# A change to a kernel

A Trainium2 kernel in raw Bass. Each change is traced through the code before it is run; then its result is given, and at the end why.

## The inputs

From the reference program:

~~~python
kernel_name = 'mk_xattn_ffn_d1_seqx_r4_f8a158'
~~~

The reference program's inputs, by name, type and shape:

~~~text
x: float32 [16, 112, 512]
ctx_2048: float32 [16, 375, 512]
mask_BxS2_bk0: bool [16, 375]
L0_ffn_gate_weight: float32 [64, 512]
L0_ffn_gate_up_proj: float32 [64, 384, 512]
L0_ffn_down_proj: float32 [64, 512, 192]
L0_ffn_similarity: float32 [64, 64]
~~~

## The kernel

This version passes the check below. Parts that the changes do not touch are left out, as marked.

~~~python
from contextlib import ExitStack
import concourse.bass as bass
from concourse import mybir
ALU = mybir.AluOpType
ACT = mybir.ActivationFunctionType
AX = mybir.AxisListType.X
F32 = mybir.dt.float32
F32R = mybir.dt.float32r
BF16 = mybir.dt.bfloat16
I32 = mybir.dt.int32
U32 = mybir.dt.uint32
U8 = mybir.dt.uint8
P = 128
B, T, D = 16, 112, 512
# ... lines 15 to 17 left out
DK = D // P
E, TOPK, SELK = 64, 8, 4
THRESH = 0.5
F = 192
FR = F - P
# ... lines 23 to 34 stand in the diff
OVER_STEPS = TOK // OVER
SIZES = [(2, 3, 128), (8, 3, 112), (7, 3, 96), (17, 2, 128), (16, 2, 112), (12, 2, 96), (1, 2, 80)]
RANKED = [(nt, m) for n, nt, m in SIZES for _ in range(n)]
STATIC = len(RANKED)
CAP_STEPS = []
_first = 0
for _i, (_n, _nt, _m) in enumerate(SIZES):
    _first += _n
    _next = SIZES[_i + 1][1] * SIZES[_i + 1][2] if _i + 1 < len(SIZES) else 0
    CAP_STEPS.append((_first, _nt * _m - _next))
# ... lines 45 to 51 stand in the diff
assert STATIC == E - 1
EPS = 1e-5
SCALE = float(D) ** -0.5
NEG = 1e30
LOW_KEY = -87.33
class At:
# ... lines 58 to 60 left out
        self.four, self.turn4 = n % 4, n // 4
    def on(self, ring):
        return self.n % ring
    def nth(self, ring):
        return self.n // ring
    def __sub__(self, lag):
        return At(self.n - lag)
class Unit:
    def __init__(self, n, g=None):
        self.loop = g is not None
        self.slot = n
        self.nt, self.m = RANKED[n] if n < STATIC else (1, OVER)
        self.rows = self.nt * self.m
        self.n = n if g is None else g + n
        self.t0 = TILES_BEFORE[n] if g is None else g + TILES_BEFORE[n]
        self.tile = TILES_BEFORE[n]
    def on(self, ring):
        return self.slot % ring
    def turn(self, ring):
        return self.n // ring if not self.loop else self.n - self.slot + self.slot // ring
    def turn_of_tile(self, ring, t):
        earlier = sum(1 for v in range(self.slot) if v % ring == self.slot % ring and RANKED[v][0] > t)
        return earlier if not self.loop else self.n - self.slot + earlier
    def sums(self):
        return self.slot % 2
    def landed(self, back):
        upto = max(self.slot - back + 1, 0)
        tiles = sum(nt for v, (nt, m) in enumerate(RANKED[:upto]) if v % 2 == (self.slot - back) % 2)
        return tiles * 16
    def landed_before(self):
        tiles = sum(nt for v, (nt, m) in enumerate(RANKED[:self.slot]) if v % 2 == self.slot % 2)
        return tiles * 16 if not self.loop else (self.n - self.slot + tiles) * 16
    def units_freed(self, ring):
        return self.n if self.loop else max(self.n - ring + 1, 0)
# ... lines 95 to 103 stand in the diff
        def two(name, shape, dt=F32):
            return [sb(f"{name}{i}", shape, dt) for i in range(2)]
        early = ExitStack()
        def sb1(name, shape, dt=F32):
            return early.enter_context(nc.sbuf_tensor(name, shape, dt))
        def two1(name, shape, dt=F32):
            return [sb1(f"{name}{i}", shape, dt) for i in range(2)]
        def rstd_tiles(name):
            return {k: early.enter_context(nc.sbuf_tensor(f"rstd_{name}_{k}", [T, 1], F32)) for k in ("var", "log", "rough", "square", "half", "exact")}
        def sem(name):
            return stack.enter_context(nc.semaphore(name))
        def sems(name, n):
            return [sem(f"{name}{i}") for i in range(n)]
        def sem2(name):
            return [sem(f"{name}{i}") for i in range(2)]
        bank = [stack.enter_context(nc.psum_tensor(f"bank{i}", [P, 512], F32)) for i in range(8)]
        ident = sb("ident", [P, P])
# ... lines 121 to 126 left out
        col_i = sb("col_i", [P, MAX_OVER], I32)
        col = sb("col", [P, MAX_OVER])
        part_of = sb("part_of", [2, 1]); from_last = sb("from_last", [2, E]); list_base = sb("list_base", [2, E], BF16)
        spread_to = sb("spread_to", [T, P])
        turn_of = sb("turn_of", [T, P - T, ENTERS])
        column_is = sb("column_is", [T, ENTERS])
        cap_is = sb("cap_is", [E, len(SIZES)])
        cap = sb("cap", [E, 1])
        over_thr = sb("over_thr", [E, OVER_STEPS])
# ... lines 136 to 150 stand in the diff
        cp = sb("cp", [E, 1]); tot = sb("tot", [E, 1]); sec = sb("sec", [E, 1])
        rep = sb("rep", [E, 1]); repl = sb("repl", [E, 1]); diff = sb("diff", [E, 1])
        ahead = sb("ahead", [E, E]); own_key = sb("own_key", [E, 1]); all_keys = sb("all_keys", [E, E])
        rank = sb("rank", [E, 1]); perm = sb("perm", [E, E])
        of_expert = sb("of_expert", [E, 4]); of_rank = sb("of_rank", [E, 4])
        over_is = sb("over_is", [E, OVER_STEPS]); nover = sb("nover", [E, 1]); nover_b = sb("nover_b", [E, 16], BF16)
# ... lines 157 to 172 stand in the diff
        mask_s = [sb1(f"mask_s{i}", [T, M], U8) for i in range(MASKS)]
        st_a = sb1("st_a", [T, 6]); mv_a = sb1("mv_a", [T, 2]); rstd_a = rstd_tiles("a")
        xn = two1("xn", [T, D])
        xnT = two1("xnT", [P, DK, T])
        madd = two1("madd", [T, M])
        shift_a = sb1("shift_a", [T, 1]); shift_c = sb1("shift_c", [T, 1])
# ... lines 179 to 185 left out
        xn2T = two1("xn2T", [P, DK, T])
        lmax = sb1("lmax", [T, 1])
        key = two1("key", [T, E + NSENT])
        key8 = sb1("key8", [T, TOPK])
        key4 = sb1("key4", [T, TOPK])
        rest = sb1("rest", [T, 2, E + NSENT])
        mk = two1("mk", [T, 2, E], BF16)
        run = two1("run", [T, 2, E], BF16)
        eall = two1("eall", [T, E])
# ... lines 195 to 204 stand in the diff
        h = sb("h", [P, 2, WIDE])
        hh = two("hh", [P, 2, WIDE], F32R)
        hl = two("hl", [P, 2, WIDE], F32R)
        ys = two("ys", [P, 3, D])
        const_pool = sem("const_pool"); const_dve = sem("const_dve"); const_in = sem("const_in")
# ... lines 210 to 216 stand in the diff
        xn2T_ps = sem("xn2T_ps"); logit_ps = sem("logit_ps"); place_ps = sem("place_ps"); spread_ps = sem("spread_ps")
        xnT_sb = sem("xnT_sb"); probs_sb = sem("probs_sb"); pT_sb = sem("pT_sb"); xn2T_sb = sem("xn2T_sb")
        exps_sb = sem("exps_sb"); rough_a = sem("rough_a"); rough_c = sem("rough_c")
        tabled = [sem(f"tabled{i}") for i in range(4)]
        plan_ps = sem("plan_ps"); c_plan = sem("c_plan")
        w1_in = [sem(f"w1_in{i}") for i in range(RAW1)]; w2_in = sem2("w2_in")
        list_in = [sem(f"list_in{i}") for i in range(LISTS)]
        gathered = [[sem(f"gathered{i}_{t}") for t in range(3)] for i in range(XGS)]; scattered = sem2("scattered"); cleared_sum = sem("cleared_sum"); merged = sem("merged"); kept = sem("kept")
# ... lines 225 to 233 stand in the diff
                eng.sem_inc(spacer, 1)
        def wait(eng, s, value):
            if not isinstance(value, int) or value > 0:
                eng.wait_ge(s, value)
        class Chain:
            count = 0
            def __init__(self, eng, s, told, n):
                self.eng, self.s, self.told, self.base, self.c = eng, s, told, n * told, 0
            def link(self, ins, tell=False, alone=False):
                if tell:
                    self.c += 1
                    ins.then_inc(self.s, 1)
                    yield
                    if self.c < self.told:
                        (split_wait if alone else wait)(self.eng, self.s, self.base + self.c)
                else:
                    Chain.count += 1
                    mine = Chain.count
                    ins.then_inc(linked, 1)
                    yield
                    self.eng.wait_ge(linked, mine)
            def done(self):
# ... lines 256 to 270 left out
        def batches(slot, *stages):
            for lag, stage in stages:
                b = slot - lag
                if 0 <= b.n < B:
                    stage(b)
# ... lines 276 to 278 left out
        def y_bank(u, t):
            return bank[5 + (u.tile + t) % 3]
# ... lines 281 to 285 left out
        def early_stage(do, n, *args):
            if 0 <= n <= STATIC:
                do(Unit(n), *args)
        def overs_of(eng):
            eng.wait_ge(c_plan, PLAN)
            return eng.value_load(prow[0:1, NOVERS:NOVERS + 1], min_val=1, max_val=MAX_OVER - 1)
        def over_loop(eng, late, early):
            overs = overs_of(eng)
            with eng.Fori(0, overs) as g:
                late(Unit(STATIC, g))
                early(Unit(STATIC, g + 1))
            return overs
        block = stack.enter_context(nc.Block())
# ... lines 299 to 305 stand in the diff
            def load_mask(b):
                wait(sp, madd_s, b.n - MASKS + 1)
# ... lines 308 to 314 left out
            def store(b):
                sp.wait_ge(c_resid, b.n * RESID + 1)
# ... lines 317 to 337 stand in the diff
                if s.n in CLEAR_AT:
                    for i in range(CLEAR_AT.index(s.n) * ROWS // P // len(CLEAR_AT), (CLEAR_AT.index(s.n) + 1) * ROWS // P // len(CLEAR_AT)):
                        clear_sum(i)
                batches(s, (-3, load_x), (-3, load_mask), (-2, load_ctxT), (-1, load_ctx))
                if s.n == -1:
                    sp.dma_start(gw_s[:], gwT).then_inc(const_in, 16)
# ... lines 344 to 350 stand in the diff
                at = bass.ds(u.n - STATIC + 2 * E + MAX_OVER, 1) if u.loop else (
                    slice(E + u.n, E + u.n + 1) if u.n < STATIC else slice(2 * E + MAX_OVER, 2 * E + MAX_OVER + 1))
# ... lines 353 to 359 stand in the diff
                if u.slot < STATIC:
                    at = sp.value_load(prow[0:1, u.n:u.n + 1], min_val=0, max_val=E - 1) * LIST
                else:
# ... lines 363 to 369 stand in the diff
                for i in range(W1_PARTS):
                    part = slice(i * W1_PART, (i + 1) * W1_PART)
                    sp.dma_start(raw1[u.on(RAW1)][:, part], w1[bass.ds(e, 1), :, part].rearrange("a p f -> (a p) f")
                                 ).then_inc(w1_in[u.on(RAW1)], 16)
            def load_w2(u):
                split_wait(sp, w2l_s, u.units_freed(2))
                e = weights_of(u)
                sp.dma_start(raw2[u.on(2)][:, 0, :], w2a[bass.ds(e, 1)].rearrange("a p f -> (a p) f")).then_inc(w2_in[u.on(2)], 16)
                sp.dma_start(raw2[u.on(2)][0:FR, 1, :], w2b[bass.ds(e, 1)].rearrange("a p f -> (a p) f")).then_inc(w2_in[u.on(2)], 16)
# ... lines 379 to 381 left out
            for i in range(4):
                sp.wait_ge(tabled[i], B // 4 * ENTERS * 16)
# ... lines 384 to 387 left out
            for r in range(STATIC):
                if r + 4 == STATIC:
                    sp.wait_ge(c_plan, PLAN)
# ... lines 391 to 400 left out
            split_wait(sp, scattered[1], (overs + SUM_TILES[1]) * 16)
            sp.wait_ge(merged, 16)
            split_wait(sp, list_in[LAST.on(LISTS)], (overs + LAST.turn(LISTS) + 1) * 16)
            split_wait(sp, w1_in[LAST.on(RAW1)], (overs + LAST.turn(RAW1) + 1) * 16 * W1_PARTS)
            split_wait(sp, w2_in[LAST.on(2)], (overs + LAST.turn(2) + 1) * 32)
            split_wait(sp, gathered[LAST.on(XGS)][0], (overs + LAST.turn_of_tile(XGS, 0) + 1) * 16)
        @block.gpsimd
        def _(pool):
            nc.gpsimd.memset(ident[:], 0.0).then_inc(cleared, 1)
            pool.wait_ge(cleared, 1)
# ... lines 411 to 423 stand in the diff
                                    pattern=[[1, E]], channel_multiplier=-1).then_inc(const_pool, 1)
            nc.gpsimd.memset(ones_b[:], 1.0).then_inc(const_pool, 1)
            nc.gpsimd.memset(minus[:], -1.0).then_inc(const_pool, 1)
            nc.gpsimd.memset(ones_f[:], 1.0).then_inc(const_pool, 1)
            nc.gpsimd.iota(col_i[:], [[1, MAX_OVER]], base=0, channel_multiplier=0).then_inc(const_pool, 1)
            nc.gpsimd.iota(row_i[:], [[0, 1]], base=0, channel_multiplier=1).then_inc(const_pool, 1)
            nc.gpsimd.affine_select(out=spread_to[:], in_=spread_to[:], compare_op=ALU.is_ge, fill=0.0, base=T * ENTERS,
                                    pattern=[[-ENTERS, P]], channel_multiplier=1).then_inc(cleared, 1)
# ... lines 432 to 445 stand in the diff
            for p in range(2):
                nc.gpsimd.memset(pr[p][:, M:MP], 0.0).then_inc(const_pool, 1)
            for i in range(NSENT):
# ... lines 449 to 509 stand in the diff
            overs = overs_of(pool)
            with pool.Fori(0, overs) as g:
# ... lines 512 to 518 stand in the diff
        @block.vector
        def _(dve):
            v = nc.vector
            def norm(b):
                ch = Chain(dve, c_norm, NORM, b.n)
                dve.wait_ge(x_in[b.on(XS)], (b.nth(XS) + 1) * 16)
# ... lines 525 to 542 left out
            def score(b):
# ... lines 544 to 547 left out
                wait(dve, c_resid, (b.n - 1) * RESID)
# ... lines 549 to 551 left out
            def resid(b):
# ... lines 553 to 557 left out
                wait(dve, x1_out[b.on(STORED)], b.nth(STORED) * 16)
                wait(dve, xn2_s, b.n - STORED + 1)
# ... lines 560 to 571 left out
            def top(b):
# ... lines 573 to 583 left out
                wait(dve, c_place, (b.n - 1) * PLACE)
                yield from ch.link(v.tensor_scalar(mk[b.par][:], rest[:, :, 0:E], 4.5, None, ALU.is_gt))
                wait(dve, place_ps, b.n)
                yield from ch.link(v.tensor_tensor(run[1 - b.par][:], run[b.par][:], mk[b.par][:], ALU.add), tell=True)
                ch.done()
            def place_entries(b):
                ch = Chain(dve, c_place, PLACE, b.n)
                dve.wait_ge(exps_sb, b.n + 1)
                yield from ch.link(v.reciprocal(einv[:], esum[b.par][:]))
                yield from ch.link(v.scalar_tensor_tensor(pm[:], eall[b.par][:], einv[:], mk[b.par][:, 1, :], ALU.mult, ALU.mult))
# ... lines 594 to 613 stand in the diff
                dve.wait_ge(const_in, 32)
                v.tensor_copy(col[:], col_i[:]).then_inc(const_dve, 1)
                v.tensor_copy(row[:], row_i[:]).then_inc(const_dve, 1)
                v.tensor_scalar(not_ident[:], ident[0:E, 0:E], -1.0, 1.0, ALU.mult, ALU.add).then_inc(const_dve, 1)
                v.tensor_reduce(column_is[:], turn_of[:].rearrange("t p c -> t c p"), AX, ALU.add).then_inc(const_dve, 1)
                dve.wait_ge(const_dve, 4)
                v.tensor_scalar(part_of[:], row[0:2], float(LIST_PARTS[1] - LIST_PARTS[0]), float(LIST_PARTS[0]), ALU.mult, ALU.add).then_inc(const_dve, 1)
                v.tensor_scalar(from_last[:], col[0:2, 0:E], -1.0, float(E), ALU.mult, ALU.add).then_inc(const_dve, 1)
                v.tensor_scalar(over_row[:], col[0:1, :], float(OVER), None, ALU.mult).then_inc(const_dve, 1)
                v.tensor_copy(of_expert[:, 0:1], row[0:E]).then_inc(const_dve, 1)
                v.tensor_tensor(simd[:], sim_s[:], not_ident[:], ALU.mult).then_inc(const_dve, 1)
                for i, (end, step) in enumerate(CAP_STEPS):
                    v.tensor_scalar(cap_is[:, i:i + 1], row[0:E], float(end), float(step), ALU.is_lt, ALU.mult).then_inc(const_dve, 1)
                dve.wait_ge(const_dve, 9 + len(CAP_STEPS))
                v.tensor_tensor(sime[:], simd[:], ident[0:E, 0:E], ALU.add).then_inc(const_dve, 1)
                v.tensor_reduce(cap[:], cap_is[:], AX, ALU.add).then_inc(const_dve, 1)
                v.tensor_scalar(list_base[:], from_last[:], part_of[:], None, ALU.mult).then_inc(const_dve, 1)
                dve.wait_ge(const_dve, 12 + len(CAP_STEPS))
                v.tensor_scalar(over_thr[:], col[0:E, 0:OVER_STEPS], float(OVER), cap[:], ALU.mult, ALU.add).then_inc(const_dve, 1)
                dve.wait_ge(const_dve, DVE_CONSTS)
            def slot(s):
# ... lines 635 to 643 left out
            plan_row = bank[1]
# ... lines 645 to 678 left out
            def over_rows():
                yield from ch.link(v.tensor_copy(cum[:], bank[0][0:E, 208:209]))
                yield from ch.link(v.tensor_tensor(before_[:], cum[:], nover[:], ALU.subtract))
                yield from ch.link(v.scalar_tensor_tensor(entry[:], of_rank[:, 0:1], float(LIST), cap[:], ALU.mult, ALU.add))
                yield from ch.link(v.tensor_scalar(begun[:], col[0:E, :], before_[:], None, ALU.is_ge))
                yield from ch.link(v.scalar_tensor_tensor(owns[:], col[0:E, :], cum[:], begun[:], ALU.is_lt, ALU.mult))
                yield from ch.link(v.scalar_tensor_tensor(first[:], before_[:], -float(OVER), entry[:], ALU.mult, ALU.add))
                yield from ch.link(v.tensor_scalar(of_rank[:, 3:4], first[:], -float(PAD_LIST), None, ALU.add), tell=True)
            def over_row_values():
                yield from ch.link(v.tensor_scalar(prow[:, NOVERS:NOVERS + 1], bank[0][0:1, 224:225], 1.0, None, ALU.max))
# ... lines 689 to 696 stand in the diff
            turns(static_rows())
            turns(overs())
# ... lines 699 to 702 left out
            ch.done()
            def h_gate(u):
                W = u.rows
                dve.wait_ge(silu_s, u.n * 2 + 1)
                dve.wait_ge(gu_ps, u.n * 3 + 2)
                wait(dve, hh_s, u.n)
                wait(dve, hl_s, u.n)
                v.tensor_tensor(h[:, 0, 0:W], sg[:, 0, 0:W], bank[1][:, 0:W], ALU.mult).then_inc(h_s, 1)
            def h_rest(u):
# ... lines 712 to 714 left out
                v.tensor_tensor(h[0:FR, 1, 0:W], sg[0:FR, 1, 0:W], bank[2][FR:P, 0:W], ALU.mult).then_inc(h_s, 1)
                v.tensor_tensor(h[FR:P, 1, 0:W], sg[0:FR, 1, 0:W], bank[2][FR:P, 0:W], ALU.mult).then_inc(h_s, 1)
            def h_low(u):
                W = u.rows
                dve.wait_ge(h_s, u.n * 3 + 3)
                dve.wait_ge(hh_s, u.n + 1)
                wait(dve, y_ps, u.tiles_freed(2))
                v.tensor_tensor(hl[u.on(2)][:, :, 0:W], h[:, :, 0:W], hh[u.on(2)][:, :, 0:W].bitcast(F32),
                                ALU.subtract).then_inc(hl_s, 1)
            def x_low(u, ts):
                wait(dve, gu_ps, u.units_freed(2) * 3)
# ... lines 726 to 731 left out
            def w1_low(u):
                dve.wait_ge(w1h_s, u.n + 1)
                wait(dve, gu_ps, u.units_freed(2) * 3)
                v.tensor_tensor(w1l[u.on(2)][:].rearrange("p c f -> p (c f)"), raw1[u.on(RAW1)][:],
                                w1h[u.on(2)][:].rearrange("p c f -> p (c f)").bitcast(F32), ALU.subtract).then_inc(w1l_s, 1)
            def w2_low(u):
                dve.wait_ge(w2h_s, u.n + 1)
                wait(dve, y_ps, u.tiles_freed(2))
# ... lines 740 to 763 left out
        def _(act):
# ... lines 765 to 769 left out
            def copy_xn2T(b):
                act.wait_ge(xn2T_ps, b.n + 1)
                wait(act, logit_ps, b.n - 1)
                a.copy(xn2T[b.par][:], bank[4][:, 0:DK * T].rearrange("p (c t) -> p c t", c=DK)).then_inc(xn2T_sb, 1)
            def exps(b):
                act.wait_ge(c_top, b.n * TOP + 1)
                wait(act, c_place, (b.n - 1) * PLACE)
                a.activation(eall[b.par][:], key[b.par][:, 0:E], ACT.Exp, accum_out=esum[b.par][:]).then_inc(exps_sb, 1)
            def mask_add(b):
                act.wait_ge(mask_in[b.on(MASKS)], (b.nth(MASKS) + 1) * 16)
                wait(act, c_score, (b.n - 1) * SCORE)
                a.activation(madd[b.par][:], mask_s[b.on(MASKS)][:], ACT.Copy, scale=NEG, bias=-NEG).then_inc(madd_s, 1)
            def norm_x(b):
                act.wait_ge(c_normed, (b.n + 1) * NORMED)
                wait(act, xnT_ps, b.n - 1)
                a.activation(xn[b.par][:], xa[b.on(XS)][:], ACT.Identity, bias=shift_a[:], scale=rstd_a["exact"][:]).then_inc(xn_s, 1)
            def norm_x1(b):
                act.wait_ge(c_renorm, (b.n + 1) * RENORM)
                wait(act, xn2T_ps, b.n - STORED + 1)
                wait(act, xn2_out[b.on(STORED)], b.nth(STORED) * 16)
                a.activation(xn2[b.on(STORED)][:], x1[b.on(STORED)][:], ACT.Identity, bias=shift_c[:], scale=rstd_c["exact"][:]).then_inc(xn2_s, 1)
            def exp_scores(b):
                act.wait_ge(c_score, (b.n + 1) * SCORE)
                wait(act, c_resid, (b.n - 1) * RESID)
# ... lines 794 to 796 left out
            def copy_xnT(b):
                act.wait_ge(xnT_ps, b.n + 1)
                wait(act, score_ps, b.n - 1)
                a.copy(xnT[b.par][:], bank[0][:, 0:DK * T].rearrange("p (c t) -> p c t", c=DK)).then_inc(xnT_sb, 1)
            def rough(s, c, links, r):
                def stage(b):
# ... lines 803 to 805 left out
                    a.activation(r["rough"][:], r["log"][:], ACT.Exp, scale=-0.5).then_inc(s, 1)
# ... lines 807 to 817 left out
            def silu_rest(u):
                W = u.rows
                act.wait_ge(gu_ps, u.n * 3 + 3)
                a.activation(sg[0:FR, 1, 0:W], bank[2][0:FR, 0:W], ACT.Silu).then_inc(silu_s, 1)
            def h_high(u):
                W = u.rows
                act.wait_ge(h_s, u.n * 3 + 3)
# ... lines 825 to 836 stand in the diff
                    if t < u.nt:
                        act.wait_ge(xT_ps, u.t0 + t + 1)
                        a.copy(xh[u.on(2)][:, :, t * u.m:(t + 1) * u.m], turned(u, t)).then_inc(xh_s, 1)
            def w1_high(u):
                act.wait_ge(w1_in[u.on(RAW1)], (u.turn(RAW1) + 1) * 16 * W1_PARTS)
                wait(act, gu_ps, u.units_freed(2) * 3)
                a.copy(w1h[u.on(2)][:].rearrange("p c f -> p (c f)"), raw1[u.on(RAW1)][:]).then_inc(w1h_s, 1)
            def w2_high(u):
                act.wait_ge(w2_in[u.on(2)], (u.turn(2) + 1) * 32)
                wait(act, y_ps, u.tiles_freed(2))
# ... lines 847 to 872 left out
        def _(pe):
            pe.wait_ge(const_pool, 1)
# ... lines 875 to 886 left out
            def scores(b):
                pe.wait_ge(ctxT_in[b.on(CTXS)], (b.nth(CTXS) + 1) * 16)
                pe.wait_ge(xnT_sb, b.n + 1)
                wait(pe, c_score, b.n * SCORE)
# ... lines 891 to 894 left out
            def readout(b):
                pe.wait_ge(ctx_in[b.on(CTXS)], (b.nth(CTXS) + 1) * 16)
                pe.wait_ge(pT_sb, b.n + 1)
                wait(pe, c_resid, b.n * RESID)
# ... lines 899 to 902 left out
            def logits(b):
                pe.wait_ge(xn2T_sb, b.n + 1)
                wait(pe, c_top, b.n * TOP)
                for c in range(DK):
                    mm = pe.matmul(bank[5][0:T, 0:E], xn2T[b.par][:, c, :], gw_s[:, c, :],
                                   start=(c == 0), stop=(c == DK - 1))
                mm.then_inc(logit_ps, 1)
            def places(b):
                pe.wait_ge(c_top, (b.n + 1) * TOP)
                wait(pe, c_place, b.n * PLACE)
                pe.matmul(bank[6][0:T, 0:E], ones_b[0:2, 0:T], list_base[:], start=True, stop=False)
                pe.matmul(bank[6][0:T, 0:E], tri[:], mk[b.par][:, 1, :], start=False, stop=False)
                mm = pe.matmul(bank[6][0:T, 0:E], minus[:], run[b.par][:, 1, :], start=False, stop=True)
                mm.then_inc(place_ps, 1)
# ... lines 917 to 924 stand in the diff
                for c in range(DK):
                    mm = pe.transpose(bank[0][:, c * T:(c + 1) * T], xn[b.par][:, c * P:(c + 1) * P], ident[0:T, 0:T])
                mm.then_inc(xnT_ps, 1)
            def slot(s):
                if s.n == 1:
                    pe.wait_ge(const_pool, CONSTS)
# ... lines 931 to 937 left out
            pe.wait_ge(c_top, B * TOP)
# ... lines 939 to 942 left out
            pe.wait_ge(c_plan, 1)
# ... lines 944 to 946 left out
            pe.wait_ge(c_plan, 3)
            pe.matmul(bank[0][0:E, 208:224], tri_incl[:], nover_b[:], start=True, stop=True)
            pe.matmul(bank[0][0:1, 224:240], nover_b[:, 0:1], ones_b[0:E, 0:16], start=True, stop=True).then_inc(plan_ps, 1)
# ... lines 950 to 956 stand in the diff
                for t in ts:
                    if t < u.nt:
                        pe.wait_ge(gathered[u.on(XGS)][t], (u.turn_of_tile(XGS, t) + 1) * 16)
                        wait(pe, xl_s, freed_before(u, t, 2))
                        for c in range(DK):
                            mm = pe.transpose(turned(u, t)[:, c, :], xg[u.on(XGS)][0:u.m, t, c * P:(c + 1) * P],
                                              ident[0:u.m, 0:u.m])
                        mm.then_inc(xT_ps, 1)
            def gate_up(u, m):
# ... lines 966 to 968 left out
                pe.wait_ge(xl_s, u.t0 + u.nt)
# ... lines 970 to 980 left out
            def down(u):
                b = u.on(2)
                pe.wait_ge(hl_s, u.n + 1)
                pe.wait_ge(w2l_s, u.n + 1)
                for t in range(u.nt):
                    wait(pe, ys_s, freed_before(u, t, 3))
# ... lines 987 to 1001 left out
            down(Unit(STATIC - 1))
            def late(u):
                for m in range(3):
                    gate_up(u, m)
                down(u)
# ... lines 1007 to 1014 stand in the diff
    import concourse.bacc as bacc
    from concourse.bass_utils import run_bass_kernel_spmd
    ctx = np.pad(np.asarray(ctx_2048), ((0, 0), (0, MP - M), (0, 0)))
    ctxT = ctx.transpose(0, 2, 1).reshape(B, DK, P, MP).transpose(0, 2, 1, 3)
    ctx = ctx.reshape(B, MK, MC, D).transpose(0, 2, 1, 3)
    gwT = np.asarray(L0_ffn_gate_weight).T.reshape(DK, P, E).transpose(1, 0, 2)
    gu = np.asarray(L0_ffn_gate_up_proj)
    gate, up = gu[:, :F], gu[:, F:]
# ... lines 1023 to 1032 left out
    args = [nc.dram_tensor(k, a.shape, mybir.dt.from_np(a.dtype), kind="ExternalInput").ap() for k, a in data.items()]
    args.append(nc.dram_tensor("out_rows", (ROWS, D), F32, kind="ExternalOutput").ap())
    program(nc, *args)
    rows = run_bass_kernel_spmd(nc, [data], core_ids=[0]).results[0]["out_rows"]
    return rows[:TOK].reshape(B, T, D)
~~~

## The check

Each version is built for the chip and then run in the instruction-level simulator with its race detector on. The run must end, and the outputs must be finite and agree with the reference within bounds. A version can fail by a data race, a semaphore race, a deadlock, NaN or inf, wrong values, a read of memory that it has not written, or a refusal by the build. The simulator fills memory that was never written with NaN and refuses most reads of bytes that still belong to an earlier tile.

## Change 1, to the kernel above

~~~diff
--- before.py
+++ after.py
@@ -23,12 +23,13 @@
 TOK = B * T
 LIST_PARTS = (2048, 192)
 LIST = sum(LIST_PARTS)
-FILLED = 2048
+LINE = 16
+BLANKS = 80
+NEAR = 560
 PADS = 512
 OVER = 128
 PAD_LIST = E * LIST
 ROWS = TOK + PADS
-ROW = D + E
 ENTERS = T * TOPK // P
 NSENT = TOPK - SELK
 MAX_OVER = 128
@@ -45,7 +46,7 @@
 TILES_BEFORE = [sum(nt for nt, m in RANKED[:u]) for u in range(STATIC + 1)]
 SUM_TILES = [sum(nt for nt, m in RANKED[i::2]) for i in range(2)]
 WIDE = max(nt * m for nt, m in RANKED)
-RAW1, LISTS, WTS, XGS = 3, 8, 4, 3
+RAW1, LISTS, XGS = 3, 8, 3
 W1_PARTS = 3
 W1_PART = DK * 2 * F // W1_PARTS
 XS, CTXS, MASKS, STORED = 6, 3, 4, 3
@@ -95,9 +96,9 @@
     def tiles_freed(self, ring):
         return self.t0 if self.loop else TILES_BEFORE[max(self.n - ring + 1, 0)]
 def program(nc, x, ctx, ctxT, mask, gwT, w1, w2a, w2b, sim, out):
-    table = nc.dram_tensor("list_table", (PAD_LIST + PADS, 1), I32, kind="Internal").ap()
+    table = nc.dram_tensor("list_table", (PAD_LIST + PADS, LINE), I32, kind="Internal").ap()
     second = nc.dram_tensor("second_sum", (ROWS, D), F32, kind="Internal").ap()
-    normed = nc.dram_tensor("normed_tokens", (ROWS, ROW), F32, kind="Internal").ap()
+    normed = nc.dram_tensor("normed_tokens", (ROWS, D), F32, kind="Internal").ap()
     with ExitStack() as stack:
         def sb(name, shape, dt=F32):
             return stack.enter_context(nc.sbuf_tensor(name, shape, dt))
@@ -136,15 +137,14 @@
         over_row = sb("over_row", [1, MAX_OVER])
         row_i = sb("row_i", [P, 1], I32)
         row = sb("row", [P, 1])
-        zeros = sb("zeros", [P, ROW])
-        blank = sb("blank", [E, PADS], I32)
+        zeros = sb("zeros", [P, D])
+        blank = sb("blank", [E, BLANKS, LINE], I32)
         sim_s = sb("sim_s", [E, E])
         gw_s = sb("gw_s", [P, DK, E])
         x1 = [sb(f"x1_{i}", [T, D]) for i in range(STORED)]
         xn2 = [sb(f"xn2_{i}", [T, D]) for i in range(STORED)]
-        wd = [sb(f"wd{i}", [T, E]) for i in range(STORED)]
         slot8 = [sb(f"slot8_{i}", [P, ENTERS], I32) for i in range(4)]
-        token = [sb(f"token_{i}", [P, ENTERS], I32) for i in range(4)]
+        token = [sb(f"token_{i}", [P, ENTERS, LINE], I32) for i in range(4)]
         prim = sb("prim", [E, E]); pen = sb("pen", [E, E]); simd = sb("simd", [E, E])
         sime = sb("sime", [E, E]); cand = sb("cand", [E, E]); candm = sb("candm", [E, E])
         best = sb("best", [E, 8]); bidx = sb("bidx", [E, 8], U32); bidxf = sb("bidxf", [E, 1])
@@ -157,16 +157,15 @@
         cum = sb("cum", [E, 1]); before_ = sb("before_", [E, 1]); begun = sb("begun", [E, MAX_OVER])
         owns = sb("owns", [E, MAX_OVER]); entry = sb("entry", [E, 1]); first = sb("first", [E, 1])
         over_at = sb("over_at", [1, MAX_OVER])
-        prow = sb("prow", [1, 2 * E + 3 * MAX_OVER + 1], I32)
+        prow = sb("prow", [1, 2 * E + 2 * MAX_OVER + 1], I32)
         raw1 = [sb(f"raw1_{i}", [P, DK * 2 * F]) for i in range(RAW1)]
         raw2 = two("raw2_", [P, 2, D])
         w1h = two("w1h", [P, DK, 2 * F], F32R)
         w1l = two("w1l", [P, DK, 2 * F], F32R)
         w2h = two("w2h", [P, 2, D], F32R)
         w2l = two("w2l", [P, D], F32R)
-        lists = [sb(f"list{i}", [P, 3], I32) for i in range(LISTS)]
-        over_list = sb("over_list", [P, 1], I32)
-        wt = [sb(f"wt{i}", [P, 3]) for i in range(WTS)]
+        lists = [sb(f"list{i}", [P, 3, LINE], I32) for i in range(LISTS)]
+        over_list = sb("over_list", [P, 1], I32); over_wt = sb("over_wt", [P, 1])
         xa = [sb1(f"x_in{i}", [T, D]) for i in range(XS)]
         ctxT_s = [sb1(f"ctxT_s{i}", [P, DK, MP]) for i in range(CTXS)]
         ctx_s = [sb1(f"ctx_s{i}", [MC, MK, D]) for i in range(CTXS)]
@@ -195,10 +194,10 @@
         esum = two1("esum", [T, 1])
         einv = sb1("einv", [T, 1]); pm = sb1("pm", [T, E]); s8 = sb1("s8", [T, 1])
         s8c = sb1("s8c", [T, 1]); s8i = sb1("s8i", [T, 1])
-        placed = sb1("placed", [T, E]); placed8 = sb1("placed8", [T, TOPK])
-        last8 = sb1("last8", [T, ENTERS])
+        placed = sb1("placed", [T, E]); of_entry = sb1("of_entry", [T, TOPK, E]); w8 = sb1("w8", [T, TOPK])
+        entry8 = sb1("entry8", [T, 2, TOPK]); last8 = sb1("last8", [T, 2, ENTERS])
         early.close()
-        xg = [sb(f"xg{i}", [P, 3, ROW]) for i in range(XGS)]
+        xg = [sb(f"xg{i}", [P, 3, D]) for i in range(XGS)]
         xh = two("xh", [P, DK, WIDE], F32R)
         xl = two("xl", [P, DK, WIDE], F32R)
         sg = sb("sg", [P, 2, WIDE])
@@ -210,7 +209,7 @@
         filled = sem("filled")
         x_in = sems("x_in", XS); ctxT_in = sems("ctxT_in", CTXS); ctx_in = sems("ctx_in", CTXS)
         mask_in = sems("mask_in", MASKS)
-        x1_out = sems("x1_out", STORED); xn2_out = sems("xn2_out", STORED); wd_out = sems("wd_out", STORED)
+        x1_out = sems("x1_out", STORED); xn2_out = sems("xn2_out", STORED)
         c_norm = sem("c_norm"); c_normed = sem("c_normed"); c_renorm = sem("c_renorm"); xn_s = sem("xn_s"); xn2_s = sem("xn2_s"); madd_s = sem("madd_s"); c_score = sem("c_score"); c_resid = sem("c_resid")
         c_top = sem("c_top"); c_place = sem("c_place"); c_slots = sem("c_slots")
         xnT_ps = sem("xnT_ps"); score_ps = sem("score_ps"); pT_ps = sem("pT_ps"); read_ps = sem("read_ps")
@@ -225,9 +224,9 @@
         w1h_s = sem("w1h_s"); w1l_s = sem("w1l_s"); w2h_s = sem("w2h_s"); w2l_s = sem("w2l_s")
         xT_ps = sem("xT_ps"); gu_ps = sem("gu_ps"); y_ps = sem("y_ps")
         xh_s = sem("xh_s"); xl_s = sem("xl_s"); silu_s = sem("silu_s"); h_s = sem("h_s")
-        hh_s = sem("hh_s"); hl_s = sem("hl_s"); ys_s = sem("ys_s"); wt_s = sem("wt_s")
+        hh_s = sem("hh_s"); hl_s = sem("hl_s"); ys_s = sem("ys_s")
         linked = sem("linked"); cleared = sem("cleared"); spacer = sem("spacer")
-        NORM, NORMED, SCORE, RESID, RENORM, TOP, PLACE, SLOTS = 1, 1, 1, 2, 1, 2, 2, 1
+        NORM, NORMED, SCORE, RESID, RENORM, TOP, PLACE, SLOTS = 1, 1, 1, 2, 1, 2, 1, 1
         def split_wait(eng, s, value):
             wait(eng, s, value)
             if not isinstance(value, int):
@@ -299,7 +298,7 @@
         @block.sync
         def _(sp):
             CLEAR_AT = [B - 1, B, B + 1]
-            FILL_AT = 1
+            FILL_AT, FAR_AT = 1, range(2, 8)
             def load_x(b):
                 wait(sp, c_resid, (b.n - XS) * RESID + 1)
                 sp.dma_start(xa[b.on(XS)][:], x[b.n]).then_inc(x_in[b.on(XS)], 16)
@@ -317,21 +316,21 @@
                 sp.dma_start(out[b.n * T:(b.n + 1) * T, :], x1[b.on(STORED)][:]).then_inc(x1_out[b.on(STORED)], 16)
             def store_normed(b):
                 sp.wait_ge(xn2_s, b.n + 1)
-                sp.dma_start(normed[b.n * T:(b.n + 1) * T, 0:D], xn2[b.on(STORED)][:]).then_inc(xn2_out[b.on(STORED)], 16)
-            def store_weights(b):
-                sp.wait_ge(c_place, b.n * PLACE + 1)
-                sp.dma_start(normed[b.n * T:(b.n + 1) * T, D:ROW], wd[b.on(STORED)][:]).then_inc(wd_out[b.on(STORED)], 16)
+                sp.dma_start(normed[b.n * T:(b.n + 1) * T, :], xn2[b.on(STORED)][:]).then_inc(xn2_out[b.on(STORED)], 16)
+            def fill_lists(i):
+                per_expert = table[0:PAD_LIST].rearrange("(e n) c -> e (n c)", e=E)
+                sp.dma_start(per_expert[:, i * BLANKS * LINE:(i + 1) * BLANKS * LINE],
+                             blank[:].rearrange("p n c -> p (n c)")).then_inc(filled, 16)
             def fill(b):
                 sp.wait_ge(const_pool, 2)
                 for i in range(PADS // P):
                     sp.dma_start(out[TOK + i * P:TOK + (i + 1) * P, :], zeros[:, 0:D]).then_inc(filled, 16)
                     sp.dma_start(normed[TOK + i * P:TOK + (i + 1) * P, :], zeros[:]).then_inc(filled, 16)
                 sp.wait_ge(const_pool, 3)
-                per_expert = table[0:PAD_LIST].rearrange("(e n) c -> e (n c)", e=E)
-                for i in range(0, FILLED, PADS):
-                    sp.dma_start(per_expert[:, i:i + PADS], blank[:]).then_inc(filled, 16)
-                sp.dma_start(table[PAD_LIST:PAD_LIST + PADS].rearrange("(o n) c -> o (n c)", o=1),
-                             blank[0:1, :]).then_inc(filled, 16)
+                for i in range(NEAR // BLANKS):
+                    fill_lists(i)
+                sp.dma_start(table[PAD_LIST:PAD_LIST + PADS].rearrange("(p n) c -> p (n c)", p=E),
+                             blank[:, 0:PADS // E, :].rearrange("p n c -> p (n c)")).then_inc(filled, 16)
             def clear_sum(i):
                 sp.dma_start(second[i * P:(i + 1) * P, :], zeros[:, 0:D]).then_inc(cleared_sum, 16)
             def slot(s):
@@ -344,7 +343,11 @@
                     sp.dma_start(sim_s[:], sim).then_inc(const_in, 16)
                 if s.n == FILL_AT:
                     fill(s)
-                batches(s, (2, store), (3, store_normed), (5, store_weights))
+                if s.n in FAR_AT:
+                    far = LIST // BLANKS - NEAR // BLANKS
+                    for i in range(far * FAR_AT.index(s.n) // len(FAR_AT), far * (FAR_AT.index(s.n) + 1) // len(FAR_AT)):
+                        fill_lists(NEAR // BLANKS + i)
+                batches(s, (2, store), (3, store_normed))
             phase1(sp, slot)
             sp.wait_ge(c_plan, PLAN_STATIC)
             def weights_of(u):
@@ -353,7 +356,7 @@
                 return sp.value_load(prow[0:1, at], min_val=0, max_val=E - 1)
             def load_list(u):
                 if u.loop:
-                    split_wait(sp, kept, u.n - STATIC)
+                    split_wait(sp, kept, (u.n - STATIC) * KEPT)
                     split_wait(sp, gathered[u.on(XGS)][0], u.turn_of_tile(XGS, 0) * 16)
                 else:
                     wait(sp, scattered[u.sums()], u.landed(LISTS))
@@ -363,7 +366,7 @@
                     i = bass.ds(u.n - STATIC + 2 * E, 1) if u.loop else slice(2 * E, 2 * E + 1)
                     at = sp.value_load(prow[0:1, i], min_val=0, max_val=PAD_LIST)
                 rows = table[bass.ds(at, u.rows), :].rearrange("(p t) c -> p (t c)", p=u.m)
-                sp.dma_start(lists[u.on(LISTS)][0:u.m, 0:u.nt], rows).then_inc(list_in[u.on(LISTS)], 16)
+                sp.dma_start(lists[u.on(LISTS)][0:u.m, 0:u.nt, :].rearrange("p t c -> p (t c)"), rows).then_inc(list_in[u.on(LISTS)], 16)
             def load_w1(u):
                 split_wait(sp, w1l_s, u.units_freed(RAW1))
                 e = weights_of(u)
@@ -411,13 +414,17 @@
             nc.gpsimd.affine_select(out=ident[:], in_=ident[:], compare_op=ALU.not_equal, fill=1.0, base=0,
                                     pattern=[[-1, P]], channel_multiplier=1).then_inc(const_pool, 1)
             nc.gpsimd.memset(zeros[:], 0.0).then_inc(const_pool, 1)
-            nc.gpsimd.iota(blank[:], [[1, PADS]], base=TOK,
-                           channel_multiplier=0).then_inc(const_pool, 1)
+            nc.gpsimd.memset(blank[:], 0).then_inc(cleared, 1)
+            for i in range(4):
+                nc.gpsimd.memset(token[i][:], 0).then_inc(cleared, 1)
+            pool.wait_ge(cleared, 6)
+            nc.gpsimd.iota(blank[:, :, 0], [[1, BLANKS]], base=TOK,
+                           channel_multiplier=6).then_inc(const_pool, 1)
             nc.gpsimd.memset(tri[:], -1.0).then_inc(cleared, 1)
             nc.gpsimd.memset(tri_incl[:], 1.0).then_inc(cleared, 1)
             nc.gpsimd.memset(spread_to[:], 1.0).then_inc(cleared, 1)
             nc.gpsimd.memset(turn_of[:], 0.0).then_inc(cleared, 1)
-            pool.wait_ge(cleared, 5)
+            pool.wait_ge(cleared, 10)
             nc.gpsimd.affine_select(out=tri[:], in_=tri[:], compare_op=ALU.is_gt, fill=0.0, base=0,
                                     pattern=[[1, T]], channel_multiplier=-1).then_inc(const_pool, 1)
             nc.gpsimd.affine_select(out=tri_incl[:], in_=tri_incl[:], compare_op=ALU.is_ge, fill=0.0, base=0,
@@ -432,14 +439,14 @@
             nc.gpsimd.affine_select(out=turn_of[:], in_=turn_of[:], compare_op=ALU.not_equal, fill=1.0, base=0,
                                     pattern=[[-ENTERS, P - T], [-1, ENTERS]], channel_multiplier=1).then_inc(const_pool, 1)
             for i in range(4):
-                nc.gpsimd.iota(token[i][:], [[1, ENTERS]], base=T * (i - 4) - T * ENTERS,
+                nc.gpsimd.iota(token[i][:, :, 0], [[1, ENTERS]], base=T * (i - 4) - T * ENTERS,
                                channel_multiplier=ENTERS).then_inc(cleared, 1)
-            pool.wait_ge(cleared, 10)
+            pool.wait_ge(cleared, 15)
             nc.gpsimd.affine_select(out=spread_to[:], in_=spread_to[:], compare_op=ALU.is_ge, fill=0.0,
                                     base=-T * ENTERS + ENTERS - 1, pattern=[[ENTERS, P]], channel_multiplier=-1
                                     ).then_inc(const_pool, 1)
             for i in range(4):
-                nc.gpsimd.iota(token[i][0:T, :], [[0, ENTERS]], base=T * (i - 4), channel_multiplier=1).then_inc(const_pool, 1)
+                nc.gpsimd.iota(token[i][0:T, :, 0], [[0, ENTERS]], base=T * (i - 4), channel_multiplier=1).then_inc(const_pool, 1)
             for p in range(2):
                 for i in range(NSENT):
                     nc.gpsimd.memset(key[p][:, E + i:E + i + 1], float(i + 1)).then_inc(const_pool, 1)
@@ -449,61 +456,46 @@
                 nc.gpsimd.memset(key4[:, SELK + i:SELK + i + 1], float(i + 1)).then_inc(const_pool, 1)
             nc.gpsimd.memset(of_expert[:], 0.0).then_inc(const_pool, 1)
             nc.gpsimd.memset(run[0][:], 0.0).then_inc(const_pool, 1)
-            pool.wait_ge(filled, FILLS * 16)
             def enter(b):
+                if b.n == 0:
+                    pool.wait_ge(filled, FILLS * 16)
+                if b.n == NEAR // T:
+                    pool.wait_ge(filled, (FILLS + (LIST - NEAR) // BLANKS) * 16)
                 split_wait(pool, c_slots, (b.n + 1) * SLOTS)
                 for k in range(ENTERS):
                     pool.indirect_dma_start(table, bass.IndirectOffsetOnAxis(ap=slot8[b.four][:, k:k + 1], axis=0),
-                                            token[b.four][:, k:k + 1], None).then_inc(tabled[b.four], 16)
+                                            token[b.four][:, k, :], None).then_inc(tabled[b.four], 16)
             phase1(pool, lambda s: batches(s, (4, enter)))
             for i in range(STORED):
                 stores = len(range(i, B, STORED))
                 pool.wait_ge(xn2_out[i], stores * 16)
-                pool.wait_ge(wd_out[i], stores * 16)
                 pool.wait_ge(x1_out[i], stores * 16)
             pool.wait_ge(cleared_sum, ROWS // P * 16)
             pool.wait_ge(c_plan, PLAN_STATIC)
             def gather(u):
                 split_wait(pool, list_in[u.on(LISTS)], (u.turn(LISTS) + 1) * 16)
                 split_wait(pool, xT_ps, u.tiles_freed(XGS))
-                split_wait(pool, wt_s, u.units_freed(XGS))
                 for t in range(u.nt):
                     pool.indirect_dma_start(xg[u.on(XGS)][0:u.m, t, :], None, normed,
-                                            bass.IndirectOffsetOnAxis(ap=lists[u.on(LISTS)][0:u.m, t:t + 1], axis=0)
+                                            bass.IndirectOffsetOnAxis(ap=lists[u.on(LISTS)][0:u.m, t, 0:1], axis=0)
                                             ).then_inc(gathered[u.on(XGS)][t], 16)
-            def weights(u):
-                for t in range(u.nt):
-                    split_wait(pool, gathered[u.on(XGS)][t], (u.turn_of_tile(XGS, t) + 1) * 16)
-                split_wait(pool, ys_s, u.tiles_freed(WTS))
-                if u.slot < STATIC:
-                    at = slice(u.n, u.n + 1)
-                else:
-                    first_over = 2 * E + 2 * MAX_OVER
-                    at = bass.ds(u.n - STATIC + first_over, 1) if u.loop else slice(first_over, first_over + 1)
-                e = pool.value_load(prow[0:1, at], min_val=0, max_val=E - 1)
-                nc.gpsimd.tensor_copy(wt[u.on(WTS)][0:u.m, 0:u.nt],
-                                      xg[u.on(XGS)][0:u.m, 0:u.nt, bass.ds(e + D, 1)].rearrange("p t o -> p (t o)")
-                                      ).then_inc(wt_s, 1)
             def scatter(u):
                 split_wait(pool, scattered[u.sums()], u.landed_before())
                 for t in range(u.nt):
                     split_wait(pool, ys_s, u.t0 + t + 1)
-                    pool.indirect_dma_start((out, second)[u.sums()], bass.IndirectOffsetOnAxis(ap=lists[u.on(LISTS)][0:u.m, t:t + 1], axis=0),
+                    pool.indirect_dma_start((out, second)[u.sums()], bass.IndirectOffsetOnAxis(ap=lists[u.on(LISTS)][0:u.m, t, 0:1], axis=0),
                                             ys[u.on(2)][0:u.m, t, :], None, compute_op=ALU.add).then_inc(scattered[u.sums()], 16)
             gather(Unit(0))
             gather(Unit(1))
-            weights(Unit(0))
             for r in range(STATIC + 2):
-                if r + 2 == STATIC:
-                    pool.wait_ge(c_plan, PLAN)
                 early_stage(gather, r + 2)
-                early_stage(weights, r + 1)
                 stage(scatter, r - 2)
             def keep_list(u):
                 split_wait(pool, scattered[u.sums()], u.landed_before())
-                nc.gpsimd.tensor_copy(over_list[:], lists[u.on(LISTS)][:, 0:1]).then_inc(kept, 1)
+                nc.gpsimd.tensor_copy(over_list[:], lists[u.on(LISTS)][:, 0, 0:1]).then_inc(kept, 1)
+                nc.gpsimd.tensor_copy(over_wt[:], lists[u.on(LISTS)][:, 0, 1:2].bitcast(F32)).then_inc(kept, 1)
             def scatter_over(u):
-                split_wait(pool, kept, u.n - STATIC + 1)
+                split_wait(pool, kept, (u.n - STATIC + 1) * KEPT)
                 split_wait(pool, ys_s, u.t0 + 1)
                 pool.indirect_dma_start(second, bass.IndirectOffsetOnAxis(ap=over_list[:], axis=0),
                                         ys[u.on(2)][0:u.m, 0, :], None, compute_op=ALU.add).then_inc(scattered[u.sums()], 16)
@@ -512,7 +504,6 @@
                 keep_list(Unit(STATIC, g))
                 gather(Unit(STATIC, g + 1))
                 scatter_over(Unit(STATIC, g))
-                weights(Unit(STATIC, g + 1))
             pool.wait_ge(scattered[0], SUM_TILES[0] * 16)
             split_wait(pool, scattered[1], (overs + SUM_TILES[1]) * 16)
             pool.dma_start(out[0:TOK, :], second[0:TOK, :], accum_op=ALU.add, max_dma_last_dim=8192).then_inc(merged, 16)
@@ -594,20 +585,26 @@
                 yield from ch.link(v.tensor_reduce(s8[:], pm[:], AX, ALU.add))
                 yield from ch.link(v.tensor_scalar(s8c[:], s8[:], 1e-12, None, ALU.max))
                 yield from ch.link(v.reciprocal(s8i[:], s8c[:]))
-                wait(dve, wd_out[b.on(STORED)], b.nth(STORED) * 16)
-                yield from ch.link(v.tensor_scalar(wd[b.on(STORED)][:], pm[:], s8i[:], None, ALU.mult), tell=True)
                 dve.wait_ge(place_ps, b.n + 1)
                 wait(dve, spread_ps, b.n)
                 yield from ch.link(v.tensor_tensor(placed[:], bank[6][0:T, 0:E], mk[b.par][:, 1, :], ALU.mult))
-                yield from ch.link(v.max(placed8[:], placed[:]))
-                yield from ch.link(v.tensor_scalar(last8[:], column_is[:], placed8[:, TOPK - 1:TOPK], None, ALU.mult), tell=True)
+                yield from ch.link(v.max(entry8[:, 0, :], placed[:]))
+                wide = [T, TOPK, E]
+                yield from ch.link(v.tensor_tensor(of_entry[:], placed[:].unsqueeze(1).to_broadcast(wide),
+                                                   entry8[:, 0, :].unsqueeze(2).to_broadcast(wide), ALU.is_equal))
+                yield from ch.link(v.tensor_tensor(of_entry[:], of_entry[:], pm[:].unsqueeze(1).to_broadcast(wide), ALU.mult))
+                yield from ch.link(v.tensor_reduce(w8[:], of_entry[:], AX, ALU.add))
+                yield from ch.link(v.tensor_scalar(entry8[:, 1, :], w8[:], s8i[:], None, ALU.mult))
+                yield from ch.link(v.tensor_scalar(last8[:, 0, :], column_is[:], entry8[:, 0, TOPK - 1:TOPK], None, ALU.mult))
+                yield from ch.link(v.tensor_scalar(last8[:, 1, :], column_is[:], entry8[:, 1, TOPK - 1:TOPK], None, ALU.mult), tell=True)
                 ch.done()
             def publish(b):
                 ch = Chain(dve, c_slots, SLOTS, b.n)
                 dve.wait_ge(spread_ps, b.n + 1)
                 wait(dve, tabled[b.four], b.turn4 * ENTERS * 16)
                 yield from ch.link(v.tensor_scalar(slot8[b.four][:], bank[7][:, 0:ENTERS], -1.0, float(PAD_LIST), ALU.mult, ALU.add))
-                yield from ch.link(v.tensor_scalar(token[b.four][:], token[b.four][:], 4 * T, None, ALU.add), tell=True)
+                yield from ch.link(v.tensor_copy(token[b.four][:, :, 1].bitcast(F32), bank[7][:, ENTERS:2 * ENTERS]))
+                yield from ch.link(v.tensor_scalar(token[b.four][:, :, 0], token[b.four][:, :, 0], 4 * T, None, ALU.add), tell=True)
                 ch.done()
             def constants():
                 dve.wait_ge(const_pool, CONSTS)
@@ -689,8 +686,8 @@
                 yield from ch.link(v.tensor_tensor(over_at[:], plan_row[0:1, 384:512], over_row[:], ALU.mult))
                 yield from ch.link(v.scalar_tensor_tensor(prow[:, 2 * E:2 * E + MAX_OVER], plan_row[0:1, 0:MAX_OVER], float(PAD_LIST),
                                                           over_at[:], ALU.add, ALU.add))
-                yield from ch.link(v.tensor_copy(prow[:, 2 * E + MAX_OVER:2 * E + 3 * MAX_OVER],
-                                                 plan_row[0:1, MAX_OVER:3 * MAX_OVER]), tell=True)
+                yield from ch.link(v.tensor_copy(prow[:, 2 * E + MAX_OVER:2 * E + 2 * MAX_OVER],
+                                                 plan_row[0:1, MAX_OVER:2 * MAX_OVER]), tell=True)
             dve.wait_ge(plan_ps, 1)
             turns(replaceable(), ranks(), remap())
             dve.wait_ge(plan_ps, 2)
@@ -825,12 +822,13 @@
                 wait(act, y_ps, u.tiles_freed(2))
                 a.copy(hh[u.on(2)][:, :, 0:W], h[:, :, 0:W]).then_inc(hh_s, 1)
             def y_out(u):
-                act.wait_ge(wt_s, u.n + 1)
+                if u.loop:
+                    split_wait(act, kept, (u.n - STATIC + 1) * KEPT)
                 wait(act, scattered[u.sums()], u.landed_before() if u.loop else u.landed(2))
                 for t in range(u.nt):
                     act.wait_ge(y_ps, u.t0 + t + 1)
-                    a.activation(ys[u.on(2)][0:u.m, t, :], y_bank(u, t)[0:u.m, :], ACT.Copy,
-                                 scale=wt[u.on(WTS)][0:u.m, t:t + 1]).then_inc(ys_s, 1)
+                    of_row = over_wt[:] if u.loop else lists[u.on(LISTS)][0:u.m, t, 1:2].bitcast(F32)
+                    a.activation(ys[u.on(2)][0:u.m, t, :], y_bank(u, t)[0:u.m, :], ACT.Copy, scale=of_row).then_inc(ys_s, 1)
             def x_high(u, ts):
                 wait(act, gu_ps, u.units_freed(2) * 3)
                 for t in ts:
@@ -917,8 +915,9 @@
             def spread(b):
                 pe.wait_ge(c_place, (b.n + 1) * PLACE)
                 wait(pe, c_slots, b.n * SLOTS)
-                pe.matmul(bank[7][:, 0:ENTERS], ident[0:T, :], placed8[:, 0:ENTERS], start=True, stop=False)
-                pe.matmul(bank[7][:, 0:ENTERS], spread_to[:], last8[:], start=False, stop=True).then_inc(spread_ps, 1)
+                both = bank[7][:, 0:2 * ENTERS].rearrange("p (v k) -> p v k", v=2)
+                pe.matmul(both, ident[0:T, :], entry8[:, :, 0:ENTERS], start=True, stop=False)
+                pe.matmul(both, spread_to[:], last8[:], start=False, stop=True).then_inc(spread_ps, 1)
             def turn_xn(b):
                 pe.wait_ge(xn_s, b.n + 1)
                 wait(pe, xnT_sb, b.n)
@@ -950,7 +949,6 @@
             pe.wait_ge(c_plan, 4)
             pe.matmul(bank[1][0:1, 0:128], of_rank[:, 3:4], owns[:], start=True, stop=True)
             pe.matmul(bank[1][0:1, 128:256], of_rank[:, 2:3], owns[:], start=True, stop=True)
-            pe.matmul(bank[1][0:1, 256:384], of_rank[:, 0:1], owns[:], start=True, stop=True)
             pe.matmul(bank[1][0:1, 384:512], ones_f[:], owns[:], start=True, stop=True).then_inc(plan_ps, 1)
             pe.wait_ge(c_plan, PLAN)
             def turn_rows(u, ts):
@@ -1007,8 +1005,9 @@
             over_loop(pe, late, lambda u: turn_rows(u, (0,)))
 DVE_CONSTS = 13 + len(CAP_STEPS)
 CONSTS = 20 + 3 * NSENT
-FILLS = 2 * PADS // P + FILLED // PADS + 1
-NOVERS = 2 * E + 3 * MAX_OVER
+FILLS = 2 * PADS // P + NEAR // BLANKS + 1
+NOVERS = 2 * E + 2 * MAX_OVER
+KEPT = 2
 PLAN_STATIC, PLAN = 2, 5
 def kernel(x, ctx_2048, mask_BxS2_bk0, L0_ffn_gate_weight, L0_ffn_gate_up_proj, L0_ffn_down_proj, L0_ffn_similarity):
     import numpy as np
~~~

### Trace

1. Hunks in order.
   - Constants: LINE=16, BLANKS=80, NEAR=560 replace FILLED; ROW and WTS go.
   - `table` becomes (PAD_LIST+PADS, 16) and `normed` loses its weight columns.
   - `blank`, `token`, `lists` gain a LINE axis; `over_wt`, `of_entry`, `w8`, `entry8` are new; `wd`, `wt`, `placed8` go.
   - Semaphores `wd_out` and `wt_s` go; PLACE becomes 1.
   - SP: `fill_lists`, near fills at slot 1, far fills at slots 2 to 7, all on `filled`; `store_weights` goes; `load_list` moves full lines.
   - Pool: memsets and iotas of the line buffers; `enter` takes the `filled` waits; `weights` goes; `keep_list` does two copies (KEPT=2).
   - DVE: `place_entries` finds each entry's weight; `publish` adds a copy. `prow` shrinks.
   - ACT `y_out` takes its scale from `lists` or `over_wt`. PE `spread` writes 14 columns of bank 7, and the plan loses one matmul.

2. Pool constants. Does the count on `cleared` match? ident gives 1, blank 1, token 4: 6. Then tri, tri_incl, spread_to, turn_of: 10. The first spread_to select makes 11 and four iotas make 15. The three waits are 6, 10 and 15, so each overwrite follows its memset. `blank`'s iota is still the third `const_pool` increment, which serves SP's `sp.wait_ge(const_pool, 3)`.

3. Fill geometry. LIST = 2240 = 28*80. NEAR gives 7 fills, far gives 21. `21*i//6` for i = 0..6 yields 0, 3, 7, 10, 14, 17, 21, so slots 2 to 7 cover all 21 without overlap. The tail is 64*8 = 512 lines. FILLS = 2*4+7+1 = 16, and the `fill` loop issues 8+7+1 = 16. Fill values run to 1792+6*63+79 = 2249, below ROWS = 2304. Batches 0 to 4 place at most 5*112 = 560 entries per expert, so they stay inside the near part. Positions are disjoint from the far fills.

4. The waits on `filled`. `enter(0)` has `pool.wait_ge(filled, FILLS * 16)`, which is 256. The total posted is (16+21)*16 = 592. Can increments other than the 16 near fills meet 256?
   - SP issues the near fills at slot 1. At slot 2 it reaches `if s.n in FAR_AT` before that slot's `batches`, and issues three far DMAs, `.then_inc(filled, 16)`, on the same semaphore.
   - Between them lie only slot 1's loads and stores. `store` needs b = -1 and `store_normed` b = -2, so neither runs. `load_x(4)` has a nonpositive threshold. `load_mask(4)` needs madd_s >= 1. None waits on `filled`, and none waits on Pool having passed its wait.
   - Pool reaches `enter` in slot 4, and SP does not wait for that slot. Far increments can therefore be in flight before the wait at 256 is satisfied.

5. Does the shared SP queue close it? The Trainium skill's DMA page says completion is not FIFO per issuing engine, and that two DMAs in flight on one semaphore can fill each other's count. Its remedy is one semaphore per in-flight slot. So 256 may be made of, say, 15 near fills complete, part of the sixteenth, and engine completions of a far fill. The wait then passes while a near line of `table` may be unwritten, and `enter(0)` scatters to lines which a late fill would overwrite. The old code waited once for the total of all fills, where no later increment existed. The other printed waits hold back the next increments: `scatter` waits `landed_before()` before issuing, and `publish` waits `tabled` before reuse. This one does not.

6. The second wait, in `enter(5)`: (16+21)*16 = 592, the total, so it is unambiguous. Is there a deadlock? SP's slot 7 far fills follow slot 6's batches, which need `store(4)` and `store_normed(3)`; those depend on batches 3 and 4, whose early stages do not need `enter(5)`. `publish(9)` does, much later. No cycle appears in the printed lines.

7. `place_entries`. `pm` is masked by `mk[:,1]`, `placed` holds distinct positive values for the chosen experts, and `entry8[:,0]` holds the top eight. Equality picks one expert per entry, `pm` is summed into `w8` and scaled by `s8i`. The link calls order each read after its write. `einv`, `pm` and `s8` are DVE-only in the printed lines. PLACE = 1 fits the single `tell`, and `places`, `spread` and `exps` use PLACE symbolically.

8. `spread`. `both` is 14 contiguous columns of bank 7, and the moving operands are [T, 2, 7], the same shape. `publish` reads 0:7 and 7:14. `wait(pe, c_slots, b.n * SLOTS)` holds the next spread until both reads have finished, since the telling instruction comes last. `token` is rewritten only after `wait(dve, tabled[b.four], ...)`.

9. Weight lifetime. `y_out` reads `lists` after `y_ps`, which follows gather and transpose. `load_list` waits on the scatter of the unit eight back, which waits `ys_s`, which follows that read. In the loop, `over_wt` is read after kept reaches 2*(g+1), and is overwritten only after `landed_before()`, behind the previous scatter. Dropping `wt_s` loses nothing else.

10. Pads. The blank period falls from 512 to 80, so a unit with more than 80 pads may repeat a pad row within or across its tiles. Pads carry weight 0 and `rows[:TOK]` drops those rows, so values hold; how many pads a unit has depends on the inputs. Whether repeated pad rows are reported as a race cannot be read here. `prow` and NOVERS agree at 2*64+2*128 = 384.

11. Weighing. The wait for 256 on `filled`, met by near or far increments with nothing ordering the far ones after it, exists on every schedule and comes early, in `enter(0)`. The pad repetition is later and conditional. The forecast is a semaphore race on `filled`; the remaining chance is that the detector accepts same-queue fills as ordered.

Verdict before the run: it fails with a semaphore race (chance of passing: 17 in 100).

### Result

The version failed with a semaphore race.

~~~text
SemaphoreRace: Pool (I-4438) waits for semaphore $103 filled >= 256, which can be met by SP (I-74) (incremented it to 16), SP (I-75) (incremented it to 32), SP (I-76) (incremented it to 48), SP (I-77) (incremented it to 64), SP (I-78) (incremented it to 80), SP (I-79) (incremented it to 96), SP (I-80) (incremented it to 112), SP (I-81) (incremented it to 128), SP (I-83) (incremented it to 144), SP (I-84) (incremented it to 160), SP (I-85) (incremented it to 176), SP (I-86) (incremented it to 192), SP (I-87) (incremented it to 208), SP (I-88) (incremented it to 224), SP (I-89) (incremented it to 240), SP (I-90) (incremented it to 256) and also by SP (I-81) (incremented it to 128), SP (I-83) (incremented it to 144), SP (I-84) (incremented it to 160), SP (I-85) (incremented it to 176), SP (I-86) (incremented it to 192), SP (I-87) (incremented it to 208), SP (I-88) (incremented it to 224), S
~~~

## Trying a fix

Steps 4 and 5 found this fault: the message, cut at its end, shows Pool's wait for `filled` >= 256 met by an alternative set that skips I-80 and earlier fills. The far fills need their own semaphore, which keeps them early and makes both waits exact totals.

~~~diff
--- before.py
+++ after.py
@@ -207,5 +207,5 @@
         ys = two("ys", [P, 3, D])
         const_pool = sem("const_pool"); const_dve = sem("const_dve"); const_in = sem("const_in")
-        filled = sem("filled")
+        filled = sem("filled"); far_filled = sem("far_filled")
         x_in = sems("x_in", XS); ctxT_in = sems("ctxT_in", CTXS); ctx_in = sems("ctx_in", CTXS)
         mask_in = sems("mask_in", MASKS)
@@ -318,8 +318,8 @@
                 sp.wait_ge(xn2_s, b.n + 1)
                 sp.dma_start(normed[b.n * T:(b.n + 1) * T, :], xn2[b.on(STORED)][:]).then_inc(xn2_out[b.on(STORED)], 16)
-            def fill_lists(i):
+            def fill_lists(i, told):
                 per_expert = table[0:PAD_LIST].rearrange("(e n) c -> e (n c)", e=E)
                 sp.dma_start(per_expert[:, i * BLANKS * LINE:(i + 1) * BLANKS * LINE],
-                             blank[:].rearrange("p n c -> p (n c)")).then_inc(filled, 16)
+                             blank[:].rearrange("p n c -> p (n c)")).then_inc(told, 16)
             def fill(b):
                 sp.wait_ge(const_pool, 2)
@@ -329,5 +329,5 @@
                 sp.wait_ge(const_pool, 3)
                 for i in range(NEAR // BLANKS):
-                    fill_lists(i)
+                    fill_lists(i, filled)
                 sp.dma_start(table[PAD_LIST:PAD_LIST + PADS].rearrange("(p n) c -> p (n c)", p=E),
                              blank[:, 0:PADS // E, :].rearrange("p n c -> p (n c)")).then_inc(filled, 16)
@@ -347,5 +347,5 @@
                     far = LIST // BLANKS - NEAR // BLANKS
                     for i in range(far * FAR_AT.index(s.n) // len(FAR_AT), far * (FAR_AT.index(s.n) + 1) // len(FAR_AT)):
-                        fill_lists(NEAR // BLANKS + i)
+                        fill_lists(NEAR // BLANKS + i, far_filled)
                 batches(s, (2, store), (3, store_normed))
             phase1(sp, slot)
@@ -461,5 +461,5 @@
                     pool.wait_ge(filled, FILLS * 16)
                 if b.n == NEAR // T:
-                    pool.wait_ge(filled, (FILLS + (LIST - NEAR) // BLANKS) * 16)
+                    pool.wait_ge(far_filled, (LIST - NEAR) // BLANKS * 16)
                 split_wait(pool, c_slots, (b.n + 1) * SLOTS)
                 for k in range(ENTERS):
~~~

`filled` now receives exactly 16 increments of 16, so 256 needs them all; `far_filled` receives 21, so 336 is its total before `enter(5)`. The change freed four semaphores and this takes one back, so the count should fit. The remaining risk is a fault hidden behind the race, above all repeated pad rows with a period of 80 in one unit's accumulating scatters, or a left-out line that counts `filled`. Chance of passing: 70 in 100.

The patched version passed the check.

The pass bears out that separate counts remove the race, and this cures the fault: the far fills keep their slots, and each wait asks for its semaphore's total. No overlap and no part of the change is given up. The forecast's risks did not come true: neither the repeated pad rows nor a left-out line made the check fail. The patched version was not run on a chip.

## Why change 1 failed

The deciding rule is on the Trainium skill's DMA page: completion is not FIFO per issuing engine, and two DMAs in flight on one semaphore can fill each other's count.

Before the change these lines were protected by one wait for the total of all fills, 208, so no later increment existed to stand in for a missing one.

A chip could be harmed (not run): a late near fill could overwrite an entry that `enter` had scattered into `table`.

The trace in hindsight. The forecast was right. Steps 4 and 5 decided it, by counting 256 of 592.

Step 4 has three false parts. "before that slot's `batches`": slot 2's load batch comes before the far fills. "Between them lie only slot 1's loads and stores": slot 1's loads precede its fill, and slot 2's loads lie between, where `load_mask(5)` waits for `madd_s` at 2. "the 16 near fills": 7 are near, 8 are pad stores and 1 is the tail; step 5's "15 near fills" repeats this miscount. The conclusion stands, since none of the printed waits there depends on Pool's wait; the context loads' lines are left out.

Step 10's pad rows still have a period of 80 in the patched version, which passed. They caused no failure with these inputs; whether a unit repeated one is not shown.

Step 5's "The other printed waits hold back the next increments" is too broad. SP's waits on `const_pool` at 2 and 3 hold back nothing, since Pool goes on incrementing it; those increments come from the instructions of one engine, not from DMAs in flight together.

To carry over. When DMAs on one semaphore are split into an early and a late group with a wait at the early total, check whether anything orders the late group's increments after that wait, or after all the increments that the wait counts. If nothing does, add such an order or give each group its own semaphore.
